# A change to a kernel

A Trainium2 kernel in raw Bass. Each change is traced through the code before it is run; then its result is given, and at the end why.

## The inputs

From the reference program:

~~~python
kernel_name = 'mk_cond_seq_d2_seqx_r8_97dd11'
~~~

The reference program's inputs, by name, type and shape:

~~~text
x: float32 [16, 128, 144]
cond_1152: float32 [16, 144]
L0_cond_W_qkv: float32 [144, 432]
L0_cond_b_qkv: float32 [432]
L0_cond_W_proj: float32 [144, 144]
L0_cond_b_proj: float32 [144]
L0_cond_W_fc1: float32 [144, 576]
L0_cond_b_fc1: float32 [576]
L0_cond_W_fc2: float32 [576, 144]
L0_cond_b_fc2: float32 [144]
L0_cond_W_ada: float32 [144, 864]
L0_cond_b_ada: float32 [864]
L1_cond_P: float32 [144, 64]
L1_cond_W: float32 [2016, 144]
L1_cond_b: float32 [2016]
~~~

## The kernel

This version passes the check below. Parts that the changes do not touch are left out, as marked.

~~~python
from contextlib import ExitStack
from math import factorial
import concourse.bass as bass
from concourse import mybir
ALU = mybir.AluOpType
ACT = mybir.ActivationFunctionType
AX = mybir.AxisListType
F32 = mybir.dt.float32
BF16 = mybir.dt.bfloat16
I32 = mybir.dt.int32
class Links:
    def __init__(self, eng, sem, apart=None):
        self.eng, self.sem, self.base, self.n, self.apart = eng, sem, 0, 0, apart
    def link(self, ins):
        self.n += 1
        ins.then_inc(self.sem, 1)
        wait(self.eng, self.sem, self.base + self.n, self.apart)
    def mark(self, ins):
        self.n += 1
        ins.then_inc(self.sem, 1)
        return self.n
    def need(self, mark):
        wait(self.eng, self.sem, self.base + mark, self.apart)
    def paired(self, body, per, first, loop_first, loop_last, last):
        for b in range(first, loop_first):
            body(b, b % 2)
        if loop_last < loop_first:
# ... lines 28 to 35 left out
        self.n += per * (loop_last - loop_first + 1)
        for b in range(loop_last + 1, last + 1):
            body(b, b % 2)
def wait(eng, sem, value, apart=None):
    if isinstance(value, int) and value <= 0:
        return
    eng.wait_ge(sem, value)
    if apart is not None and not isinstance(value, int):
        eng.sem_inc(apart, 1)
def adaln_block_then_rotation(nc, x, cond, W_qkv, b_qkv, W_proj, b_proj, W_fc1, b_fc1, W_fc2, b_fc2,
                              W_ada, b_ada, P, W, bvec, gates_dram, out):
    B, L, C = x.shape
    H = 16
    D = C // H
    FF = W_fc1.shape[1]
    RD = P.shape[1]
    NSK = W.shape[0]
    EPS = 1e-6
    SCALE = float(D) ** -0.5
    C1, C2 = 128, C - 128
    K2 = C2 + 1
    SL = 32
    NC = B // 2
    FK = FF // 128
    FR = FF - 128 * FK
    NQ = B // 4
    WP = 126
    WK = NSK // WP
    N_ID, N_FILL, N_STACK = 7, 11, 4
    VS, VO = 48, 16
    SQ = 4
    DEG = 12
    THETA = 1.58
    XSQ = 12
    assert B >= 12 and DEG == 12 and L == 128 and NSK == RD * (RD - 1) // 2 and WP * WK == NSK and B % 2 == 0
    with ExitStack() as ctx:
        def sb(name, shape, dt=F32):
            return ctx.enter_context(nc.sbuf_tensor(name, shape, dt))
        def sem(name):
            return ctx.enter_context(nc.semaphore(name))
        banks = ctx.enter_context(nc.psum_tensor("banks", [128, 8, 512], F32))
# ... lines 77 to 113 left out
        QT, QM = sb("QT", [128, 4, 128]), sb("QM", [128, 4, 128])
        KT = [sb(f"KT{p}", [128, 4, 128]) for p in range(3)]
        V = [sb(f"V{p}", [128, H, VS]) for p in range(3)]
        E = sb("E", [128, 2, 4, 2, 128])
        Osb = sb("Osb", [128, 256])
        rsum = sb("rsum", [128, H])
        ON = sb("ON", [128, C])
# ... lines 121 to 135 left out
        ET = sb("ET", [RD, 2, RD])
        PT = sb("PT", [RD, C])
        Z = sb("Z", [128, 3 * RD])
# ... lines 139 to 159 left out
        s_ldc, s_lda, s_ldb, s_ldq, s_ldp, s_ldm, s_ldP = (
            sem(n) for n in ("s_ldc", "s_lda", "s_ldb", "s_ldq", "s_ldp", "s_ldm", "s_ldP"))
        s_ldx = [sem(f"s_ldx{n}") for n in range(4)]
        s_ldw = [sem(f"s_ldw{n}") for n in range(4)]
        s_win, s_sP, k_pool, k_stack = sem("s_win"), sem("s_sP"), sem("k_pool"), sem("k_stack")
# ... lines 165 to 173 left out
        s_Bs, s_Np, s_N, s_ev, s_od, s_high, s_Y, s_X, s_Xp, s_xsp, s_xs, s_xd, s_R, s_Bm, s_fro = (
            sem(n) for n in ("s_Bs", "s_Np", "s_N", "s_ev", "s_od", "s_high", "s_Y", "s_X", "s_Xp", "s_xsp", "s_xs", "s_xd", "s_R", "s_Bm", "s_fro"))
        s_Gp, s_Z, s_var1, s_rstd1, s_var2, s_rstd2 = (
            sem(n) for n in ("s_Gp", "s_Z", "s_var1", "s_rstd1", "s_var2", "s_rstd2"))
        (s_xn, s_xnT, s_hT, s_qkv, s_stk, s_V, s_kT, s_KT, s_qT, s_QT, s_S, s_max, s_qmT, s_qz, s_QM, s_ST, s_E, s_pv, s_O, s_Ot,
         s_on, s_OnT, s_oT, s_proj, s_pr, s_x1, s_st1) = (
# ... lines 180 to 189 left out
        def main_bank(b):
            return bank[2] if b < 4 else bank[7]
        def rest_bank(b):
            return bank[3] if b < 4 else bank[6]
        s_rep, s_repP, s_mod2r = (sem(n) for n in ("s_rep", "s_repP", "s_mod2r"))
        def within(b, first, last):
            return not isinstance(b, int) or first <= b <= last
        def normalizing(b):
            return within(b, -2, B - 3)
        def prepares(b):
            return within(b, -1, B - 2)
        def scoring(b):
            return within(b, 0, B - 1)
        def weighing(b):
            return within(b, 1, B)
        def closing(b):
            return within(b, 2, B + 1)
        FIRST = 3
        STEPS = {}
# ... lines 209 to 213 left out
        def columns_left(k):
            return slice(k + 1, RD + k + 1), slice(2 * RD + k, 3 * RD)
        def only(b, step):
            return isinstance(b, int) and b == step
        ENTRIES, MATRIX, POWER, HALVES, ODD, SQUARE = 2, 5, 7, 10, 11, 12
        def power(b):
            return isinstance(b, int) and POWER <= b < POWER + 3
        def squaring(b):
            return isinstance(b, int) and SQUARE <= b < SQUARE + SQ
        def scored(n):
            return banks[:, 0:4, 0:256]
        block = ctx.enter_context(nc.Block())
        @block.sync
        def _(sp):
# ... lines 228 to 230 left out
            def load_x(n):
                sp.dma_start(x_all[:, 4 * n:4 * n + 4, :], xv[:, 4 * n:4 * n + 4, :]).then_inc(s_ldx[n], 16)
            load_x(0)
            for p in range(2):
# ... lines 235 to 270 left out
            def store(n):
                sp.wait_ge(m_out, n + 1)
                sp.dma_start(out[2 * n:2 * n + 2, :, :].rearrange("b t c -> t b c"),
                             x_all[:, 2 * n:2 * n + 2, :]).then_inc(s_out, 16)
            for n in range(B // 2):
                store(n)
            sp.wait_ge(s_out, 16 * (B // 2))
        @block.gpsimd
        def _(pool):
            lk = Links(pool, o_pool, s_apart[0])
            link = lk.link
            made = {}
            def make(ins, done):
                made[done] = made.get(done, 0) + 1
                ins.then_inc(done, 1)
                pool.wait_ge(done, made[done])
            def diagonal(t, own=slice(0, 128)):
                size = t.shape[1]
                make(nc.gpsimd.affine_select(out=t, in_=zeros[own, 0:size], compare_op=ALU.not_equal, fill=1.0,
                                             base=0, pattern=[[-1, size]], channel_multiplier=1), k_id)
            def below_diagonal(t, own, fill):
                make(nc.gpsimd.affine_select(out=t, in_=zeros[own, 0:RD], compare_op=ALU.is_ge, fill=fill,
                                             base=0, pattern=[[1, RD]], channel_multiplier=-1), k_id)
            lo, hi = slice(0, 64), slice(64, 128)
            make(nc.gpsimd.memset(zeros[:, :], 0.0), k_zero)
            make(nc.gpsimd.memset(wqkv2[:, :], 0.0), k_pad)
            make(nc.gpsimd.memset(wfc1b[:, :], 0.0), k_pad)
            diagonal(ident[:, :])
            for own in (lo, hi):
                diagonal(eye2[own, :], own)
            for own in (lo, hi):
                below_diagonal(negmask[own, :], own, -1.0)
            for own in (lo, hi):
                make(nc.gpsimd.affine_select(out=upper[own, :], in_=zeros[own, 0:RD], compare_op=ALU.is_ge, fill=1.0,
                                             base=0, pattern=[[-1, RD]], channel_multiplier=1), k_id)
            assert made[k_id] == N_ID
            for t, value in ((hT2, 1.0), (qstk[0], 0.0), (qstk[1], 0.0), (kstk, 0.0), (V[0], 0.0), (V[1], 0.0), (V[2], 0.0),
                             (wskT2, 0.0)):
                nc.gpsimd.memset(t[...], value).then_inc(k_pool, 1)
            pool.wait_ge(k_pool, 7)
            nc.gpsimd.memset(kstk[:, :, D:D + 1], 1.0).then_inc(k_stack, 1)
            for p in range(3):
                nc.gpsimd.memset(V[p][:, :, VO + D:VO + D + 1], 1.0).then_inc(k_stack, 1)
            def inverse_roots(first, last, seen, n, done):
                wait(pool, seen, n, s_apart[0])
                var = mv[:, first:last, 1:2].rearrange("p b a -> p (b a)")
                link(nc.gpsimd.tensor_scalar(rstd[:, first:last], var, EPS, None, ALU.add))
                nc.gpsimd.tensor_tensor(rstd[:, first:last], rstd[:, first:last], mhalf[:, first:last],
                                        ALU.pow).then_inc(done, 1)
            pool.wait_ge(k_fill, 3)
            inverse_roots(0, 4, s_var1, 1, s_rstd1)
            def square_root(k):
                wait(pool, s_Gstep, k + 1)
                at = slice(k, k + 1)
                link(nc.gpsimd.tensor_tensor(root[:, at], rec[:, at], mhalf[:, 0:1], ALU.pow))
                nc.gpsimd.tensor_tensor(nroot2[:, at], root[:, at], mtwo[:, :], ALU.mult).then_inc(s_root, 1)
            def masked_column(k):
                wait(pool, s_Bstep, k)
                nc.gpsimd.tensor_tensor(zm[:, :], Z[:, k + 2 * RD:k + 2 * RD + 1], negmask[:, k:k + 1],
                                        ALU.mult).then_inc(s_zm, 1)
            def column_cleared(b):
                pool.wait_ge(s_qmT, b + 1)
                nc.gpsimd.memset(qstk[b % 2][:, :, D:D + 1], 0.0).then_inc(s_qz, 1)
            def added(b):
                pool.wait_ge(s_pr, b + 1)
                nc.gpsimd.tensor_tensor(x_all[:, b, :], x_all[:, b, :], tmp[:, :], ALU.add).then_inc(s_x1, 1)
            def scales_of_U():
                pool.wait_ge(s_Bstep, RD - 1)
                nc.gpsimd.tensor_tensor(dG[:, :], Z[:, 0:RD], eye2[:, :], ALU.mult).then_inc(s_diag, 1)
                nc.gpsimd.tensor_tensor(dB[:, :], Z[:, 2 * RD:3 * RD], eye2[:, :], ALU.mult).then_inc(s_diag, 1)
                pool.wait_ge(s_dred, 2)
                link(nc.gpsimd.tensor_tensor(usc[:, 2:3], usc[:, 0:1], mhalf[:, 0:1], ALU.pow))
                link(nc.gpsimd.tensor_scalar(usc[:, 3:4], usc[:, 1:2], 0.0, -2.0, ALU.is_ge, ALU.mult))
                nc.gpsimd.tensor_scalar(usc[:, 0:1], usc[:, 3:4], 1.0, usc[:, 2:3], ALU.add, ALU.mult).then_inc(s_usc, 1)
            def attention(b):
                for q in range(4):
                    if q == 0 and within(b, 3, B + 1):
                        added(b - 3)
                    if STEPS.get((b, q), RD) < RD - 1:
                        square_root(STEPS[b, q])
                        masked_column(STEPS[b, q])
                    if q == 3 and 0 <= b < 3:
                        inverse_roots(4 * b + 4, 4 * b + 8, s_var1, b + 2, s_rstd1)
                    if q == 1 and b in (8, 12, 16):
                        inverse_roots(b - 8, b - 4, s_var2, b // 4 - 1, s_rstd2)
                    if q == 0 and within(b, 1, B - 2):
                        column_cleared(b - 1)
                    if q == 3 and b == B + 1:
                        added(B - 1)
                    if q == 1 and b == B:
                        scales_of_U()
            for k in range(FIRST):
                square_root(k)
                masked_column(k)
            for b in range(0, B + 2):
                attention(b)
            inverse_roots(B - 4, B, s_var2, 4, s_rstd2)
            pool.wait_ge(s_gld, 16)
            pool.wait_ge(s_ldm, 16 * (7 + 2 * FK))
            pool.wait_ge(s_R, 1)
            gb = Dm[:, :, :].rearrange("p c n -> p (c n)")[:, 0:C]
            for b in range(B):
                wait(pool, m_x1b, b)
                nc.gpsimd.tensor_tensor(gb, bfc2[:, :], gates[:, b, C:2 * C], ALU.mult).then_inc(m_gb, 1)
                pool.wait_ge(m_gb, b + 1)
                pool.wait_ge(m_xn, 2 * b + 2)
                nc.gpsimd.tensor_tensor(x_all[:, b, :], x_all[:, b, :], gb, ALU.add).then_inc(m_x1b, 1)
        @block.scalar
        def _(act):
            lk = Links(act, o_act)
            link = lk.link
            act.dma_start(wada1[:, :], W_ada[0:C1, :]).then_inc(s_lda, 16)
            act.dma_start(wada2[0:C2, :], W_ada[C1:C, :]).then_inc(s_lda, 16)
            act.dma_start(wada2[C2:K2, :], b_ada.rearrange("(a n) -> a n", a=1)).then_inc(s_lda, 16)
            act.wait_ge(s_ldc, 16)
            nc.scalar.activation(sexp[:, :], cond_sb[:, :], ACT.Exp, scale=-1.0).then_inc(s_sil, 1)
            act.dma_start(wqkv1[:, :], W_qkv[0:C1, :]).then_inc(s_ldq, 16)
            act.wait_ge(k_pad, 1)
            act.dma_start(wqkv2[0:C2, :], W_qkv[C1:C, :]).then_inc(s_ldq, 16)
            act.dma_start(wqkv2[C2:K2, :], b_qkv.rearrange("(a n) -> a n", a=1)).then_inc(s_ldq, 16)
            def generator_weights(n):
                act.wait_ge(s_wTp, n + 1)
                nc.scalar.activation(wskT1[:, 504 * n:504 * n + 504], bank[2 * (n % 2)][:, 0:504], ACT.Copy).then_inc(s_wTd1, 1)
            def evacuated(M, bk, seen, n, done):
                act.wait_ge(seen, n)
                nc.scalar.activation(M[:, :, :].rearrange("p c n -> p (c n)"), bank[bk][:, :], ACT.Copy).then_inc(done, 1)
            def generator_entries(n):
                act.wait_ge(s_vP, n + 1)
                nc.scalar.activation(v[:, 1 + 504 * n:505 + 504 * n], bank[5 - n % 2][0:B, 0:504], ACT.Copy).then_inc(s_v, 1)
            def modulated(b):
                act.wait_ge(s_xnT, b + 1)
                wait(act, s_qkv, b)
                for t, m, n in ((hT1[:, :], mod1, C1), (hT2[0:C2, :], mod2, C2)):
                    nc.scalar.activation(t, bank[4][0:n, (0 if n == C1 else 128):(128 if n == C1 else 256)], ACT.Identity,
                                         bias=m[:, 0, b:b + 1], scale=m[:, 1, b:b + 1]).then_inc(s_hT, 1)
            def modulated_main(b):
                act.wait_ge(m_xnT, b + 1)
                wait(act, m_fc1, b // 4 - 1)
                nc.scalar.activation(hT1q[b // 4 % 2][:, 128 * (b % 4):128 * (b % 4) + 128], main_bank(b)[:, 0:128], ACT.Identity,
                                     bias=mod1[:, 2, b:b + 1], scale=mod1[:, 3, b:b + 1]).then_inc(m_hT, 1)
            def keys_copied(b):
                act.wait_ge(s_kT, b + 1)
                wait(act, s_ST, 2 * b - 4)
                nc.scalar.activation(KT[b % 3][:, :, :].rearrange("p j t -> p (j t)"), bank[5], ACT.Copy).then_inc(s_KT, 1)
            def queries_copied(b):
                act.wait_ge(s_qT, b + 1)
                wait(act, s_S, 2 * b)
                nc.scalar.activation(QT[:, :, :].rearrange("p j t -> p (j t)"), bank[4], ACT.Copy).then_inc(s_QT, 1)
            def queries_again(b):
                act.wait_ge(s_qmT, b + 1)
                wait(act, s_ST, 2 * b)
                nc.scalar.activation(QM[:, :, :].rearrange("p j t -> p (j t)"), bank[5], ACT.Copy).then_inc(s_QM, 1)
            def stacked(b):
                act.wait_ge(s_qkv, b + 1)
                wait(act, s_qmT, b - 1)
                wait(act, s_kT, b)
                def per_head(which):
                    return bank[4][:, C * which:C * which + C].rearrange("p (h d) -> p h d", h=H)
                nc.scalar.activation(qstk[b % 2][:, :, 0:D], per_head(0), ACT.Copy, scale=SCALE).then_inc(s_stk, 1)
                nc.scalar.activation(kstk[:, :, 0:D], per_head(1), ACT.Copy).then_inc(s_stk, 1)
                wait(act, s_pv, 2 * b - 4)
                nc.scalar.activation(V[b % 3][:, :, VO:VO + D], per_head(2), ACT.Copy).then_inc(s_V, 1)
            def exponentials(b, g):
                act.wait_ge(s_ST, 2 * b + g + 1)
                wait(act, s_pv, 2 * b - 1 + g)
                nc.scalar.activation(E[:, g, :, :, :].rearrange("p r j t -> p r (j t)"), scored(g), ACT.Exp).then_inc(s_E, 1)
            def attention(b):
# ... lines 438 to 458 left out
                if power(b):
                    evacuated((N1, N2, N3)[b - POWER], 5, s_Np, b - POWER + 1, s_N)
                if squaring(b):
                    evacuated(Xm, 5, s_Xp, b - SQUARE + 1, s_X)
# ... lines 463 to 474 left out
            modulated(0)
            act.wait_ge(k_stack, N_STACK)
            stacked(0)
            keys_copied(0)
            queries_copied(0)
            for n in range(4):
                generator_weights(n)
            for b in range(0, B + 2):
                attention(b)
            def gelu(Q, k):
                if k == FK:
                    act.wait_ge(m_f4, Q + 1)
                    wait(act, m_fc2, 4 * (Q - 1))
                    nc.scalar.activation(gTl[Q % 2][:, :], bank[4][:, 0:256], ACT.Gelu_apprx_tanh).then_inc(m_gT, 1)
                else:
                    act.wait_ge(m_fc1, Q + 1)
                    nc.scalar.activation(gT[Q % 2][:, k, :], bank[k][:, :], ACT.Gelu_apprx_tanh).then_inc(m_gT, 1)
            def x2T_evacuated(Q):
                act.wait_ge(m_x2T, Q + 1)
                wait(act, m_z, Q)
                nc.scalar.activation(xT1q[:, :], bank[0][:, :], ACT.Copy).then_inc(m_xT, 1)
            def z_evacuated(Q):
                act.wait_ge(m_z, Q + 1)
                wait(act, m_rot, Q)
                nc.scalar.activation(zq[:, :], bank[2][:, 0:256], ACT.Copy).then_inc(m_zT, 1)
            for Q in range(NQ):
                for j in range(4):
                    if Q + 1 < NQ:
                        modulated_main(4 * Q + 4 + j)
                    if j == 0:
                        gelu(Q, FK)
                for k in range(FK):
                    gelu(Q, k)
            for Q in range(NQ):
                x2T_evacuated(Q)
                z_evacuated(Q)
        @block.vector
        def _(dve):
            lk = Links(dve, o_dve)
            link = lk.link
            TT, TS, STT = nc.vector.tensor_tensor, nc.vector.tensor_scalar, nc.vector.scalar_tensor_tensor
            def flat(t):
                return t[:, :, :].rearrange("p c n -> p (c n)")
            def fill(t, value):
                nc.vector.memset(t, value).then_inc(k_fill, 1)
            fill(sT2[:, :], 1.0)
            fill(mhalf[:, :], -0.5)
            fill(mtwo[:, :], -2.0)
            fill(v[:, 0:1], 0.0)
            fill(wfc2b[:, :, :], 0.0)
            fill(wproj2[:, :], 0.0)
            fill(ones[:, :], 1.0)
            fill(A0[:, :, :], 0.0)
            for p in range(2):
                fill(halves[64 * p:64 * p + 64, 0:128], 0.0)
            fill(oT2[:, :], 1.0)
            for i in range(XSQ):
                lk.mark(nc.vector.memset(limit[:, i:i + 1], 2 * (THETA * 2 ** (SQ + i)) ** 2))
                lk.mark(nc.vector.memset(halving[:, i:i + 1], 0.5 ** (i + 1)))
            dve.wait_ge(k_fill, N_FILL)
            for p in range(2):
                ins = nc.vector.memset(halves[64 * p:64 * p + 64, 64 * p:64 * p + 64], 1.0)
                lk.mark(ins) if p == 0 else link(ins)
            dve.wait_ge(s_sil, 1)
            link(TS(sexp[:, :], sexp[:, :], 1.0, None, ALU.add))
            link(nc.vector.reciprocal(sexp[:, :], sexp[:, :]))
            TT(sil[:, :], cond_sb[:, :], sexp[:, :], ALU.mult).then_inc(s_sil, 1)
            dve.wait_ge(s_sTp, 1)
            nc.vector.tensor_copy(sT1[:, :], bank[6][0:C1, 0:B]).then_inc(s_sT, 1)
            nc.vector.tensor_copy(sT2[0:C2, :], bank[6][0:C2, B:2 * B]).then_inc(s_sT, 1)
            def gram_copied():
                dve.wait_ge(k_id, N_ID)
                dve.wait_ge(s_Gp, 1)
                nc.vector.tensor_copy(Z[:, 0:RD], bank[7][:, 0:RD]).then_inc(s_Z, 1)
                nc.vector.tensor_copy(Z[:, 2 * RD:3 * RD], bank[7][:, RD:2 * RD]).then_inc(s_Z, 1)
                nc.vector.tensor_copy(Z[:, RD:2 * RD], eye2[:, :]).then_inc(s_Z, 1)
                nc.vector.tensor_copy(PT[:, :], bank[7][0:RD, 2 * RD:2 * RD + C]).then_inc(s_Z, 1)
            def moments(n):
                dve.wait_ge(s_ldx[n], 16)
                for b in range(4 * n, 4 * n + 4):
                    ins = nc.vector.bn_stats(stats[:, b, :], x_all[:, b, :])
                link(ins)
                for b in range(4 * n, 4 * n + 4):
                    ins = nc.vector.bn_aggr(mv[:, b, :], stats[:, b, :])
                ins.then_inc(s_var1, 1)
            def modulations(half, src):
                dve.wait_ge(s_adaP, half + 1)
                for m, n, o in ((mod1, C1, 0), (mod2, C2, 2 * B)):
                    nc.vector.tensor_copy(m[:, 2 * half, :], src[0:n, o:o + B]).then_inc(s_mod, 1)
                    TS(m[:, 2 * half + 1, :], src[0:n, o + B:o + 2 * B], 1.0, None, ALU.add).then_inc(s_mod, 1)
            def gates_copied():
                dve.wait_ge(s_adaP, 3)
                nc.vector.tensor_copy(gates_sb[:, :], bank[3][0:B, 128:128 + 2 * C]).then_inc(s_gsb, 1)
            def conditions_by_parity():
                dve.wait_ge(s_sT, 2)
                for to, t in ((sP1, sT1), (sP2, sT2)):
                    nc.vector.tensor_copy(to[:, :, :], t[:, :].rearrange("k (c p) -> k p c", p=2)).then_inc(s_sP, 1)
            def generator_weights(n):
                dve.wait_ge(s_wTp, n + 1)
                dve.wait_ge(k_pool, 8)
                nc.vector.tensor_copy(wskT2[0:C2, 504 * n:504 * n + 504],
                                      bank[1 + 2 * (n % 2)][0:C2, 0:504]).then_inc(s_wTd2, 1)
            def identities():
                link(nc.vector.tensor_copy(eye8[:, :, :], eye2[:, :].rearrange("p (a n) -> p a n", a=1).to_broadcast([128, 8, RD])))
            def triangles():
                dve.wait_ge(s_win, 16 * (RD - 1))
                TT(A0[:, :, :], A0[:, :, :], upper[:, :].rearrange("p (a n) -> p a n", a=1).to_broadcast([128, NC, RD]),
                   ALU.mult).then_inc(s_L, 1)
            def generator(part):
                if part == 0:
                    dve.wait_ge(s_LTp, 1)
                    TT(flat(Bm), bank[5], flat(A0), ALU.subtract).then_inc(s_Bm, 1)
                if part == 1:
                    dve.wait_ge(s_Bm, 1)
                    link(TT(flat(A0), flat(Bm), flat(Bm), ALU.mult))
                if part == 2:
                    nc.vector.tensor_reduce(rowsq[:, :], A0[:, :, :], AX.X, ALU.add).then_inc(s_rsq, 1)
            eye_c = eye2[:, :].rearrange("p (a n) -> p a n", a=1).to_broadcast([128, NC, RD])
            def scaled(part):
                def each(t):
                    return t[:, :].rearrange("p (a i) -> p a i", a=1).to_broadcast([128, NC, XSQ])
                if part == 0:
                    dve.wait_ge(s_frp, 1)
                    nc.vector.tensor_copy(fro[:, :], bank[5][:, 0:NC]).then_inc(s_fro, 1)
                    dve.wait_ge(s_fro, 1)
                    link(TT(over[:, :, :], fro[:, :].rearrange("p (c a) -> p c a", a=1).to_broadcast([128, NC, XSQ]),
                            each(limit), ALU.is_gt))
                if part == 1:
                    link(TT(over[:, :, :], over[:, :, :], each(halving), ALU.mult))
                    link(nc.vector.tensor_reduce(nsc[:, :], over[:, :, :], AX.X, ALU.add))
                if part == 2:
                    link(TS(nsc[:, :], nsc[:, :], -(0.5 ** SQ), 0.5 ** SQ, ALU.mult, ALU.add))
                    TT(Bm[:, :, :], Bm[:, :, :], nsc[:, :].rearrange("p (c a) -> p c a", a=1).to_broadcast([128, NC, RD]),
                       ALU.mult).then_inc(s_Bs, 1)
            def even(j):
                return (-1) ** j / factorial(2 * j)
            def odd(j):
                return (-1) ** j / factorial(2 * j + 1)
            def first_power(part):
                dve.wait_ge(s_N, 1)
                if part == 0:
                    STT(flat(evenL), flat(N1), even(1), flat(eye8), ALU.mult, ALU.add).then_inc(s_ev, 1)
                if part == 1:
                    STT(flat(oddL), flat(N1), odd(1), flat(eye8), ALU.mult, ALU.add).then_inc(s_od, 1)
                if part == 2:
                    STT(flat(evenH), flat(N1), even(4) / even(3), flat(eye8), ALU.mult, ALU.add).then_inc(s_ev, 1)
                if part == 3:
                    STT(flat(oddH), flat(N1), odd(4) / odd(3), flat(eye8), ALU.mult, ALU.add).then_inc(s_od, 1)
            def second_power(part):
                dve.wait_ge(s_N, 2)
                dve.wait_ge(s_ev, 2)
                dve.wait_ge(s_od, 2)
                if part == 0:
                    STT(flat(evenL), flat(N2), even(2), flat(evenL), ALU.mult, ALU.add).then_inc(s_ev, 1)
                if part == 1:
                    STT(flat(oddL), flat(N2), odd(2), flat(oddL), ALU.mult, ALU.add).then_inc(s_od, 1)
                if part == 2:
                    STT(flat(evenH), flat(N2), even(5) / even(3), flat(evenH), ALU.mult, ALU.add).then_inc(s_ev, 1)
                if part == 3:
                    STT(flat(oddH), flat(N2), odd(5) / odd(3), flat(oddH), ALU.mult, ALU.add).then_inc(s_od, 1)
            def third_power():
                dve.wait_ge(s_N, 3)
                dve.wait_ge(s_ev, 4)
                STT(flat(evenH), flat(N3), even(6) / even(3), flat(evenH), ALU.mult, ALU.add).then_inc(s_ev, 1)
            def halves_joined(part):
                dve.wait_ge(s_high, 1)
                dve.wait_ge(s_od, 4)
                if part == 0:
                    STT(flat(evenL), bank[5], even(3), flat(evenL), ALU.mult, ALU.add).then_inc(s_ev, 1)
                if part == 1:
                    STT(flat(oddL), bank[4], odd(3), flat(oddL), ALU.mult, ALU.add).then_inc(s_od, 1)
            def exponential(part):
                dve.wait_ge(s_high, 2)
                dve.wait_ge(s_ev, 6)
                if part == 0:
                    TT(flat(Ym), flat(evenL), bank[5], ALU.add).then_inc(s_Y, 1)
                if part == 1:
                    TT(flat(Xm), flat(evenL), bank[5], ALU.subtract).then_inc(s_X, 1)
            def replicas(part):
                if part == 0:
                    lk.mark(nc.vector.memset(xrq[:, :, :, :], 0.0))
                    link(nc.vector.memset(rep[:, :, :], 0.0))
                    return
                nc.vector.tensor_copy(rep[:, :, 0:C2], ident[0:C2, 0:C2].rearrange("p (a n) -> p a n", a=1)
                                      .to_broadcast([C2, FK, C2])).then_inc(s_rep, 1)
                nc.vector.tensor_reduce(onerow[:, :], ident[:, C2:128:32], AX.X, ALU.add).then_inc(s_rep, 1)
                for j in range(4):
                    ins = nc.vector.tensor_reduce(group[:, j:j + 1], ident[:, 32 * j + 32 - C2:32 * j + 32], AX.X, ALU.add)
                link(ins)
            def any_over(part):
                dve.wait_ge(s_rep, 2)
                dve.wait_ge(s_repP, 1)
                dve.wait_ge(s_anyp, 1)
                if part == 0:
                    TS(mod2r[:, 0, :], bank[4][:, 32:32 + B], onerow[:, :], None, ALU.add).then_inc(s_mod2r, 1)
                    nc.vector.tensor_copy(mod2r[:, 1, :], bank[4][:, 32 + B:32 + 2 * B]).then_inc(s_mod2r, 1)
                    return
                link(nc.vector.tensor_reduce(nsc[0:32, 0:1], bank[4][0:32, NC:2 * NC], AX.X, ALU.add))
                nc.vector.tensor_copy(flag[0:1, 0:1], nsc[0:1, 0:1]).then_inc(s_flag, 1)
# ... lines 674 to 696 left out
            def normalized(b):
                wait(dve, s_xnT, b)
                dve.wait_ge(s_rstd1, b // 4 + 1)
                TS(xn[:, :], x_all[:, b, :], mv[:, b, 0:1], rstd[:, b:b + 1], ALU.subtract, ALU.mult).then_inc(s_xn, 1)
            def normalized_again(b):
                wait(dve, m_xnT, b - 3)
                dve.wait_ge(s_rstd2, b // 4 + 1)
                TS(xnq[:, b % 4, :], x_all[:, b, 0:C1], mv[:, b, 0:1], rstd[:, b:b + 1],
                   ALU.subtract, ALU.mult).then_inc(m_xn, 1)
                TS(xrq[:, b % 4, :, 0:C2], x_all[:, b:b + 1, C1:C].to_broadcast([128, FK, C2]), mv[:, b, 0:1], rstd[:, b:b + 1],
                   ALU.subtract, ALU.mult).then_inc(m_xn, 1)
            def modulated_rest(b):
                dve.wait_ge(m_xnT, b + 1)
                wait(dve, m_fc1, b // 4 - 1)
                TS(hT2q[b // 4 % 2][:, 128 * (b % 4):128 * (b % 4) + 128], rest_bank(b)[:, 0:128], mod2r[:, 1, b:b + 1],
                   mod2r[:, 0, b:b + 1], ALU.mult, ALU.add).then_inc(m_h2, 1)
            def eliminations(k):
                G, B = k < RD - 1, k > 0
# ... lines 715 to 732 left out
                    got_pivot = lk.mark(STT(w[:, :], cB[:, :], root[:, j], bkk, ALU.add, ALU.subtract))
                if G:
                    lk.need(got_cG)
                    cols = columns_left(k)[0]
                    STT(Z[:, cols], bank[7][:, cols], cG[:, kk], Z[:, cols], ALU.mult, ALU.add).then_inc(s_Gstep, 1)
                if B:
                    lk.need(got_pivot)
                    link(nc.vector.reciprocal(w[:, :], w[:, :]))
                    link(STT(cB[:, :], c[:, :], w[:, :], cG[:, j], ALU.mult, ALU.add))
                    cols = columns_left(k)[1]
                    STT(Z[:, cols], bank[7][:, cols], cB[:, :], Z[:, cols], ALU.mult, ALU.add).then_inc(s_Bstep, 1)
            def gated(b):
                dve.wait_ge(s_proj, b + 1)
                wait(dve, s_x1, b)
                TT(tmp[:, :], bank[6][:, 256:256 + C], gates[:, b, 0:C], ALU.mult).then_inc(s_pr, 1)
            def statistics(b):
                dve.wait_ge(s_x1, b + 1)
                nc.vector.bn_stats(stats[:, b, :], x_all[:, b, :]).then_inc(s_st1, 1)
            def divided(b):
                dve.wait_ge(s_Ot, b + 1)
                wait(dve, s_OnT, b)
                slots = bank[7][:, 256:512].rearrange("p (h s) -> p h s", h=H)
                link(nc.vector.reciprocal(rsum[:, :].rearrange("p (h a) -> p h a", a=1), slots[:, :, D:D + 1]))
                TT(ON[:, :].rearrange("p (h d) -> p h d", h=H), slots[:, :, 0:D],
                   rsum[:, :].rearrange("p (h a) -> p h a", a=1).to_broadcast([128, H, D]), ALU.mult).then_inc(s_on, 1)
            def variances(first, last):
                dve.wait_ge(s_st1, last)
                for b in range(first, last):
                    ins = nc.vector.bn_aggr(mv[:, b, :], stats[:, b, :])
                ins.then_inc(s_var2, 1)
            def transposed_E():
                dve.wait_ge(s_ETp, 1)
                for p in range(2):
                    nc.vector.tensor_copy(ET[:, p, :], bank[4][0:RD, 512 - RD:512]).then_inc(s_ET, 1)
                dve.wait_ge(s_diag, 2)
                nc.vector.tensor_reduce(usc[:, 0:1], dG[:, :], AX.X, ALU.add).then_inc(s_dred, 1)
                nc.vector.tensor_reduce(usc[:, 1:2], dB[:, :], AX.X, ALU.add).then_inc(s_dred, 1)
            def scaled_UT():
                dve.wait_ge(s_UTp, 1)
                dve.wait_ge(s_usc, 1)
                TS(UT[:, :], bank[4][:, 0:C], usc[:, 0:1], None, ALU.mult).then_inc(s_UT, 1)
                TS(UTr[:, :, :], bank[4][0:RD, C - 32:C].rearrange("p (a n) -> p a n", a=1).to_broadcast([RD, 4, 32]),
                   usc[0:RD, 0:1], None, ALU.mult).then_inc(s_UT, 1)
            def U_copied():
                dve.wait_ge(s_Up, 1)
                nc.vector.tensor_copy(U1[:, :], bank[4][:, 0:RD]).then_inc(s_U, 1)
                for j in range(4):
                    TS(U2m[:, j, :], bank[4][:, RD:2 * RD], group[:, j:j + 1], None, ALU.mult).then_inc(s_U, 1)
            def maximum(b, g):
                dve.wait_ge(s_S, 2 * b + g + 1)
                wait(dve, s_qmT, b - 1)
                nc.vector.tensor_reduce(qstk[b % 2][:, 8 * g:8 * g + 8, D:D + 1].rearrange("p (j r) a -> p r (j a)", r=4),
                                        scored(g).rearrange("p r (j m) -> p r j m", j=2),
                                        AX.X, ALU.max, negate=True).then_inc(s_max, 1)
            def attention(b):
                for q in range(4):
                    if scoring(b) and q % 2 == 0:
                        maximum(b, q // 2)
                    if q == 2 and b == MATRIX:
                        generator(0)
                    if q == 2 and b == MATRIX + 1:
                        scaled(0)
                    if q == 2 and b == HALVES:
                        halves_joined(0)
                    if q == 2 and b == ODD:
                        exponential(0)
                        exponential(1)
                    if (b, q) in STEPS:
                        eliminations(STEPS[b, q])
                    if q == 1 and within(b, 3, B + 1):
                        statistics(b - 3)
                    if q == 1 and b == B + 1:
                        modulated_rest(0)
                    if q == 1 and closing(b):
                        divided(b - 2)
                    if q == 1 and b == B + 1:
                        modulated_rest(1)
                    if q == 2 and normalizing(b):
                        normalized(b + 2)
                    if q == 3 and b == B + 1:
                        modulated_rest(2)
                    if q == 3 and closing(b):
                        gated(b - 2)
                    if q == 3 and b == B + 1:
                        statistics(B - 1)
                    if q == 0 and b == B:
                        transposed_E()
                    if q == 1 and b == B:
                        scaled_UT()
                    if q == 3 and b == B:
                        U_copied()
                        dve.wait_ge(s_mod2r, 2)
                        for j in range(4):
                            normalized_again(j)
                    if q == 2 and b == B + 1:
                        more_squarings_then_R()
                    if q == 3 and b in (7, 11, 15):
                        variances(b - 7, b - 3)
                    if q == 3 and b == B + 1:
                        variances(B - 4, B)
                        modulated_rest(3)
                    if b == POWER + 1:
                        first_power(q)
                    if b == POWER + 2:
                        second_power(q)
                    if q == 0 and b == HALVES:
                        third_power()
                    if q == 3 and b == HALVES:
                        halves_joined(1)
                    if q == 1 and 0 <= b < 3:
                        moments(b + 1)
                    if q == 3 and b == 1:
                        identities()
                    if q == 2 and b == 2:
                        replicas(0)
                    if q == 3 and b == 2:
                        replicas(1)
                    if q == 3 and b == MATRIX - 1:
                        triangles()
                    if q == 3 and b == MATRIX:
                        generator(1)
                    if q == 0 and b == MATRIX + 1:
                        generator(2)
                    if q == 3 and b == MATRIX + 1:
                        scaled(1)
                    if q == 0 and b == POWER:
                        scaled(2)
                    if q >= 2 and b == POWER:
                        any_over(q - 2)
                    if q == 3 and b == 1:
                        dve.wait_ge(s_gld, 16)
            moments(0)
            modulations(0, bank[6])
            gram_copied()
            normalized(0)
            modulations(1, bank[3])
            eliminations(0)
            gates_copied()
            normalized(1)
            conditions_by_parity()
            generator_weights(0)
            eliminations(1)
            generator_weights(1)
            generator_weights(2)
            eliminations(2)
            generator_weights(3)
            for b in range(0, B + 2):
                attention(b)
            def products_evacuated():
                dve.wait_ge(s_Mp, 1)
                for n in range(4):
                    nc.vector.tensor_copy(M_all[:, 2 * n:2 * n + 2, :].rearrange("p s c -> p (s c)"),
                                          bank[n][:, 0:2 * C]).then_inc(s_M, 1)
            def x2_made(b):
                dve.wait_ge(m_fc2, b + 1)
                TT(tmp[:, :], bank[5 + b % 2][:, 0:C], gates[:, b, C:2 * C], ALU.mult).then_inc(m_tmp, 1)
                dve.wait_ge(m_tmp, b + 1)
                dve.wait_ge(m_x1b, b + 1)
                TT(x_all[:, b, :], tmp[:, :], x_all[:, b, :], ALU.add).then_inc(m_x2, 1)
                dve.wait_ge(m_x2, b + 1)
                nc.vector.tensor_copy(x2r[:, b // 4, b % 4, :], x_all[:, b, C - 32:C]).then_inc(m_x2r, 1)
            def x2T_rest_evacuated(Q):
                dve.wait_ge(m_x2T, Q + 1)
                wait(dve, m_z, Q)
                nc.vector.tensor_copy(xT2q[:, :], bank[1][:, 0:128]).then_inc(m_xT2, 1)
            def rotated_added(Q):
                dve.wait_ge(m_rot, Q + 1)
                for n in range(2):
                    two = x_all[:, 4 * Q + 2 * n:4 * Q + 2 * n + 2, :].rearrange("p b c -> p (b c)")
                    TT(two, two, bank[3 + n][:, 0:2 * C], ALU.add).then_inc(m_out, 1)
            products_evacuated()
            for Q in range(NQ):
                if Q + 1 < NQ:
                    if Q == 0:
                        for j in range(4):
                            normalized_again(4 + j)
                    for j in range(4):
                        modulated_rest(4 * Q + 4 + j)
                if Q + 2 < NQ:
                    for j in range(2):
                        normalized_again(4 * Q + 8 + j)
                for j in range(4):
                    if Q >= 1:
                        x2_made(4 * Q - 4 + j)
                    if Q + 2 < NQ and j < 2:
                        normalized_again(4 * Q + 10 + j)
            for j in range(4):
                x2_made(4 * NQ - 4 + j)
                if j == 0:
                    x2T_rest_evacuated(0)
                if j == 1:
                    x2T_rest_evacuated(1)
                if j == 2:
                    rotated_added(0)
                    x2T_rest_evacuated(2)
            rotated_added(1)
            x2T_rest_evacuated(3)
            rotated_added(2)
            rotated_added(3)
        @block.tensor
        def _(pe):
            mm = nc.tensor.matmul
            pe.wait_ge(k_id, N_ID)
            def twice(t):
                return t.rearrange("p a n -> p (a n)")
            def gram():
                pe.wait_ge(s_ldP, 64)
                mm(bank[7][:, 0:RD], twice(p1[:, :, :]), p1[:, 0, :], start=True, stop=False)
                mm(bank[7][:, 0:RD], twice(p2[:, :, :]), p2[:, 0, :], start=False, stop=True)
                mm(bank[7][:, RD:2 * RD], twice(p1[0:RD, :, :]), ident[0:RD, 0:RD], start=True, stop=True)
                mm(bank[7][0:RD, 2 * RD:2 * RD + C1], p1[:, 0, :], ident[:, :], start=True, stop=True)
                mm(bank[7][0:RD, 2 * RD + C1:2 * RD + C], p2[:, 0, :], ident[0:C2, 0:C2], start=True, stop=True).then_inc(s_Gp, 1)
# ... lines 945 to 959 left out
            def modulations(dst, kinds):
                pe.wait_ge(s_sT, 2)
                pe.wait_ge(s_lda, 48)
                for kind, col in enumerate(kinds):
                    for o, c0, n in ((0, 0, C1), (2 * B, C1, C2)):
                        cols = slice(col * C + c0, col * C + c0 + n)
                        to = dst[0:n, o + B * kind:o + B * kind + B]
                        mm(to, wada1[:, cols], sT1[:, :], start=True, stop=False)
                        ins = mm(to, wada2[:, cols], sT2[0:K2, :], start=False, stop=True)
                ins.then_inc(s_adaP, 1)
            def gate_rows():
                pe.wait_ge(s_mod, 8)
                for n, col in enumerate((2, 5)):
                    dst = bank[3][0:B, 128 + C * n:128 + C * n + C]
                    mm(dst, sT1[:, :], wada1[:, col * C:col * C + C], start=True, stop=False)
                    ins = mm(dst, sT2[0:K2, :], wada2[:, col * C:col * C + C], start=False, stop=True)
                ins.then_inc(s_adaP, 1)
            def generator_entries(n):
                dst = bank[5 - n % 2][0:B, 0:504]
                pe.wait_ge(s_sP, 2)
                mm(dst, sP1[:, :, :].rearrange("k p c -> k (p c)"), wskT1[:, 504 * n:504 * n + 504], start=True, stop=False)
                mm(dst, sP2[:, :, :].rearrange("k p c -> k (p c)"), wskT2[:, 504 * n:504 * n + 504], start=False, stop=True).then_inc(s_vP, 1)
            def both(c):
                for p in range(2):
                    yield slice(64 * p, 64 * p + 64), slice(RD * c, RD * c + RD)
            def product(bk, lhs, rhs):
                for c in range(NC):
                    for own, cols in both(c):
                        ins = mm(bank[bk][own, cols], lhs[own, c, :], rhs[own, c, :], start=True, stop=True)
                return ins
            def matrices_T(M, bk, done):
                for c in range(NC):
                    for own, cols in both(c):
                        ins = mm(bank[bk][own, cols], M[own, c, :], eye2[own, :], start=True, stop=True)
                ins.then_inc(done, 1)
            def powers(b):
                if b == POWER:
                    pe.wait_ge(s_Bs, 1)
                else:
                    pe.wait_ge(s_N, b - POWER)
                pe.wait_ge(s_KT, b + 2)
                product(5, *((Bm, Bm), (N1, N1), (N2, N1))[b - POWER]).then_inc(s_Np, 1)
            def high_halves(b):
                pe.wait_ge(s_N, 3)
                pe.wait_ge(s_ev, 5)
                pe.wait_ge(s_od, 4)
                pe.wait_ge(s_KT, b + 2)
                pe.wait_ge(s_QT, b + 2)
                product(4, N3, oddH)
                product(5, N3, evenH).then_inc(s_high, 1)
            def odd_part(b):
                pe.wait_ge(s_od, 5)
                pe.wait_ge(s_ev, 6)
                pe.wait_ge(s_KT, b + 2)
                product(5, Bm, oddL).then_inc(s_high, 1)
            def squared(b):
                pe.wait_ge(s_X, b - SQUARE + 1)
                pe.wait_ge(s_Y, b - SQUARE + 1)
                pe.wait_ge(s_KT, min(b + 2, B))
                pe.wait_ge(s_QT, min(b + 2, B))
                product(5, Ym, Xm)
                product(4, Xm, Ym).then_inc(s_Xp, 1)
            def norms(b):
                pe.wait_ge(s_rsq, 1)
                pe.wait_ge(s_KT, b + 2)
                mm(bank[5][:, 0:NC], halves[:, :], rowsq[:, :], start=True, stop=True).then_inc(s_frp, 1)
            def any_and_replicas(b):
                pe.wait_ge(s_Bs, 1)
                pe.wait_ge(s_QT, b + 2)
                pe.wait_ge(s_rep, 1)
                pe.wait_ge(s_mod, 4)
                mm(bank[4][:, 32:32 + 2 * B], rep[:, :, :].rearrange("p a n -> p (a n)"),
                   mod2[:, 2:4, :].rearrange("p k b -> p (k b)"), start=True, stop=True).then_inc(s_repP, 1)
                mm(bank[4][0:32, NC:2 * NC], ones[:, :], over[:, :, 0], start=True, stop=True).then_inc(s_anyp, 1)
            def generator_stage(b):
# ... lines 1035 to 1044 left out
                if b == MATRIX + 1:
                    norms(b)
                if b == POWER:
                    any_and_replicas(b)
                if power(b):
                    powers(b)
                if b == HALVES:
                    high_halves(b)
                if b == ODD:
# ... lines 1054 to 1056 left out
            def bank5_read(b):
# ... lines 1058 to 1064 left out
                if power(b):
                    pe.wait_ge(s_N, b - POWER + 1)
                if b == HALVES:
                    pe.wait_ge(s_ev, 6)
                if b == ODD:
# ... lines 1070 to 1073 left out
            def bank4_read(b):
                wait(pe, s_QT, min(b + 2, B))
                if 0 <= b < ENTRIES:
                    pe.wait_ge(s_v, 2 * b + 2)
                if b == POWER:
                    pe.wait_ge(s_mod2r, 2)
                    pe.wait_ge(s_flag, 1)
                if b == HALVES:
                    pe.wait_ge(s_od, 5)
                if squaring(b):
                    pe.wait_ge(s_Y, b - SQUARE + 2)
            def inputs_T(b):
                pe.wait_ge(s_xn, b + 1)
                pe.transpose(bank[4][:, 0:128], xn[:, 0:C1], ident[:, :])
                pe.transpose(bank[4][0:C2, 128:256], xn[:, C1:C], ident[:, :]).then_inc(s_xnT, 1)
            def transposed_again(b):
                pe.wait_ge(m_xn, 2 * b + 2)
                wait(pe, m_hT, b)
                wait(pe, m_h2, b)
                if b >= 12:
                    pe.wait_ge(m_tmp, b // 4 * 4 - 8)
                pe.transpose(main_bank(b)[:, 0:128], xnq[:, b % 4, :], ident[:, :])
                pe.transpose(rest_bank(b)[:, 0:128], xrq[:, b % 4, :, :].rearrange("p a n -> p (a n)"), ident[:, :]).then_inc(m_xnT, 1)
            def qkv(b):
                pe.wait_ge(s_hT, 2 * b + 2)
                mm(bank[4][:, 0:3 * C], hT1[:, :], wqkv1[:, :], start=True, stop=False)
                mm(bank[4][:, 0:3 * C], hT2[:, :], wqkv2[:, :], start=False, stop=True).then_inc(s_qkv, 1)
            def stack_T(dst, stack, done):
                for j in range(4):
                    ins = pe.transpose(dst[:, 128 * j:128 * j + 128], stack[:, 4 * j:4 * j + 4, :].rearrange("p h s -> p (h s)"),
                                       ident[:, :])
                ins.then_inc(done, 1)
            def keys_T(b):
                pe.wait_ge(s_stk, 2 * b + 2)
                wait(pe, s_QM, b - 1)
                stack_T(bank[5], kstk, s_kT)
            def queries_T(b):
                pe.wait_ge(s_stk, 2 * b + 2)
                pe.wait_ge(s_V, b + 1)
                wait(pe, s_qz, b - 1)
                stack_T(bank[4], qstk[b % 2], s_qT)
            def queries_again_T(b):
                pe.wait_ge(s_max, 2 * b + 2)
                stack_T(bank[5], qstk[b % 2], s_qmT)
# ... lines 1118 to 1141 left out
            def values(b, g):
# ... lines 1143 to 1149 left out
                for p in range(2):
                    for i in range(4):
                        own, cols = slice(32 * i, 32 * i + 32), slice(128 * g, 128 * g + 128)
                        first = VS * (8 * g + 2 * i + p) + (0 if p else VO)
                        ins = mm(bank[6][own, cols], weights[:, first:first + 32], E[:, g, 2 * (i % 2) + p, i // 2, :],
                                 start=(p == 0), stop=(p == 1))
                ins.then_inc(s_pv, 1)
            def heads_back(b):
                pe.wait_ge(s_O, b + 1)
                wait(pe, s_pr, b)
                for n in range(2):
                    cols = slice(128 * n, 128 * n + 128)
                    ins = pe.transpose(bank[7][:, 256 + 128 * n:384 + 128 * n], Osb[:, cols], ident[:, :])
                ins.then_inc(s_Ot, 1)
            def normalized_T(b):
                pe.wait_ge(s_on, b + 1)
                pe.transpose(bank[5][:, 0:128], ON[:, 0:C1], ident[:, :])
                pe.transpose(bank[5][0:C2, 128:256], ON[:, C1:C], ident[:, :]).then_inc(s_OnT, 1)
            def projection(b):
                pe.wait_ge(s_oT, 2 * b + 2)
                mm(bank[6][:, 256:256 + C], oT1[:, :], wproj1[:, :], start=True, stop=False)
                mm(bank[6][:, 256:256 + C], oT2[:, :], wproj2[:, :], start=False, stop=True).then_inc(s_proj, 1)
# ... lines 1172 to 1181 left out
            def rows_read(k):
                wait(pe, s_Gstep, min(k, RD - 1))
                wait(pe, s_Bstep, k - 1)
# ... lines 1185 to 1318 left out
            def fc1_main(Q, k):
                wait(pe, m_gT, 5 * Q - 3 + k)
                mm(bank[k][:, :], wfc1a[:, 128 * k:128 * k + 128], hT1q[Q % 2][:, :], start=True, stop=False)
            def fc1_rest(Q):
                for k in range(FK):
                    rows = slice(32 * k, 32 * k + K2)
                    ins = mm(bank[k][:, :], wfc1r[rows, :], hT2q[Q % 2][rows, :], start=False, stop=True)
                ins.then_inc(m_fc1, 1)
# ... lines 1327 to 1395 left out
def paired(eng, body, *steps):
    Links(eng, None).paired(body, 0, *steps)
_INS = ["x", "cond_1152", "L0_cond_W_qkv", "L0_cond_b_qkv", "L0_cond_W_proj", "L0_cond_b_proj", "L0_cond_W_fc1",
        "L0_cond_b_fc1", "L0_cond_W_fc2", "L0_cond_b_fc2", "L0_cond_W_ada", "L0_cond_b_ada", "L1_cond_P", "L1_cond_W",
        "L1_cond_b"]
def kernel(**inputs):
# ... lines 1402 to 1407 left out
    for name in _INS:
        a = _np.ascontiguousarray(inputs[name])
        arrays[f"in_{name}_dram"] = a
        args.append(nc.dram_tensor(f"in_{name}_dram", a.shape, _mybir.dt.from_np(a.dtype), kind="ExternalInput").ap())
    B, L, C = inputs["x"].shape
    args.append(nc.dram_tensor("gates_dram", (B, 2 * C), _mybir.dt.float32, kind="Internal").ap())
    args.append(nc.dram_tensor("out_dram", (B, L, C), _mybir.dt.float32, kind="ExternalOutput").ap())
# ... lines 1415 to 1418 left out
~~~

## The check

Each version is built for the chip and then run in the instruction-level simulator with its race detector on. The run must end, and the outputs must be finite and agree with the reference within bounds. A version can fail by a data race, a semaphore race, a deadlock, NaN or inf, wrong values, a read of memory that it has not written, or a refusal by the build. The simulator fills memory that was never written with NaN and refuses most reads of bytes that still belong to an earlier tile.

## Change 1, to the kernel above

~~~diff
--- before.py
+++ after.py
@@ -349,8 +349,8 @@
                     if STEPS.get((b, q), RD) < RD - 1:
                         square_root(STEPS[b, q])
                         masked_column(STEPS[b, q])
-                    if q == 3 and 0 <= b < 3:
-                        inverse_roots(4 * b + 4, 4 * b + 8, s_var1, b + 2, s_rstd1)
+                    if q == 3 and b in (1, 5, 9):
+                        inverse_roots(b + 3, b + 7, s_var1, b + 2, s_rstd1)
                     if q == 1 and b in (8, 12, 16):
                         inverse_roots(b - 8, b - 4, s_var2, b // 4 - 1, s_rstd2)
                     if q == 0 and within(b, 1, B - 2):
@@ -549,12 +549,12 @@
                 nc.vector.tensor_copy(Z[:, 2 * RD:3 * RD], bank[7][:, RD:2 * RD]).then_inc(s_Z, 1)
                 nc.vector.tensor_copy(Z[:, RD:2 * RD], eye2[:, :]).then_inc(s_Z, 1)
                 nc.vector.tensor_copy(PT[:, :], bank[7][0:RD, 2 * RD:2 * RD + C]).then_inc(s_Z, 1)
-            def moments(n):
-                dve.wait_ge(s_ldx[n], 16)
-                for b in range(4 * n, 4 * n + 4):
+            def moments(first, last):
+                dve.wait_ge(s_ldx[first // 4], 16)
+                for b in range(first, last):
                     ins = nc.vector.bn_stats(stats[:, b, :], x_all[:, b, :])
                 link(ins)
-                for b in range(4 * n, 4 * n + 4):
+                for b in range(first, last):
                     ins = nc.vector.bn_aggr(mv[:, b, :], stats[:, b, :])
                 ins.then_inc(s_var1, 1)
             def modulations(half, src):
@@ -807,6 +807,11 @@
                         divided(b - 2)
                     if q == 1 and b == B + 1:
                         modulated_rest(1)
+                    if q == 2 and b == POWER:
+                        any_over(0)
+                        any_over(1)
+                    if q == 2 and b == HALVES:
+                        halves_joined(1)
                     if q == 2 and normalizing(b):
                         normalized(b + 2)
                     if q == 3 and b == B + 1:
@@ -837,15 +842,15 @@
                         second_power(q)
                     if q == 0 and b == HALVES:
                         third_power()
-                    if q == 3 and b == HALVES:
-                        halves_joined(1)
-                    if q == 1 and 0 <= b < 3:
-                        moments(b + 1)
+                    if q == 3 and b < 2:
+                        moments(2 * b + 4, 2 * b + 6)
+                    if q == 3 and 2 <= b < 10:
+                        moments(b + 6, b + 7)
                     if q == 3 and b == 1:
                         identities()
-                    if q == 2 and b == 2:
+                    if q == 2 and b == 3:
                         replicas(0)
-                    if q == 3 and b == 2:
+                    if q == 2 and b == 4:
                         replicas(1)
                     if q == 3 and b == MATRIX - 1:
                         triangles()
@@ -857,11 +862,9 @@
                         scaled(1)
                     if q == 0 and b == POWER:
                         scaled(2)
-                    if q >= 2 and b == POWER:
-                        any_over(q - 2)
                     if q == 3 and b == 1:
                         dve.wait_ge(s_gld, 16)
-            moments(0)
+            moments(0, 4)
             modulations(0, bank[6])
             gram_copied()
             normalized(0)
~~~

### Trace

1. The hunks, in order.
 - Pool `attention`: the `s_var1` root batches move from (b=0,1,2; q=3) to (b=1,5,9; q=3), with ranges `b + 3..b + 7` and wait value `b + 2`. They touch `mv`, `rstd`, `s_var1`, `s_rstd1`.
 - DVE `moments(first, last)`: variable range, waits on `s_ldx[first // 4]`, touches `x_all`, `stats`, `mv`, and increments `s_var1` once per call.
 - DVE `attention`: `any_over(0)`, `any_over(1)` at (7,2) and `halves_joined(1)` at (10,2), all ahead of `normalized(b + 2)`. Bank 4, `mod2r`, `nsc`, `flag`, `oddL`.
 - DVE `attention`: moments at (b,3) for b=0..9; `replicas(0)` to (3,2), `replicas(1)` to (4,2). `xrq`, `rep`, `onerow`, `group`, `s_rep`.
 - The old `any_over` call is removed, and the first call becomes `moments(0, 4)`.

2. Size of B. Four `s_ldx` semaphores cover four batches each, and the last `inverse_roots(B - 4, B, s_var2, 4, ...)` follows batches at 8, 12, 16, so B=16. The moments calls are: prologue (0,4); b=0 gives (4,6); b=1 gives (6,8); b=2 gives (8,9); b=5 gives (11,12); b=9 gives (15,16). Every batch 0..15 is covered exactly once. The DMA semaphores are 4//4=1, 6//4=1, 8..11 → 2, 12..15 → 3, the right group each time.

3. Does `s_var1` reach the value that covers the batches the pool reads? The count is 1 after the prologue, 2 at b=0, 3 at b=1, 4 at b=2, 7 at b=5, 11 at b=9. Pool at b=1 asks for `inverse_roots(4, 8, s_var1, 3)`: count 3 means batches 6 and 7 are done. At b=5 it is (8,12) with 7: batch 11 is the seventh increment. At b=9 it is (12,16) with 11: batch 15 is the eleventh. All increments are on one engine's FIFO queue, attached to the last `bn_aggr`, so no other increment can satisfy a wait early. The pre-loop wait for 1 still means batches 0..3.

4. Does each reader see `s_rstd1` high enough? `normalized(b)` does `dve.wait_ge(s_rstd1, b // 4 + 1)`. Batch 4 is normalized at (2,2) and needs 2; the pool gives that at (1,3). Batch 8 at (6,2) needs 3, given at (5,3). Batch 12 at (10,2) needs 4, given at (9,3). Batches 2 and 3, at b=0 and b=1, need 1. Each producer precedes its consumer by whole program slots. The wait also orders the DVE read of `mv[:, b, 0:1]` behind the `bn_aggr` that wrote it, so the Trainium skill's warning about stale same-engine scalar reads (VectorE page) is met.

5. Can the later pool waits form a cycle? Pool at (5,3) stalls until DVE's (5,3) moments. Ahead of them DVE runs `gated(3)`, which waits on `s_x1` 3, and that comes from `added(2)` at pool (5,0), already past. Any `eliminations` at (5,3) need pool results; their exact waits are partly left out, but `square_root`/`masked_column` for the same slot stand before `inverse_roots` in the pool and themselves wait on that step's DVE results. For b=9, `gated(7)` needs `s_x1` 7, from `added(6)` at pool (9,0). For b=1, nothing is gated, and moments precede the `s_gld` wait.
 On the PE side, `queries_T` of batch n waits on `s_qz` n−1. Taking it one batch ahead in the slot, batch 6 at slot 5 needs 5, from `column_cleared(4)` at pool (5,0), before the stall. No backward dependency is found in the printed lines.

6. Could the delayed moments see modified x or clobber second-pass statistics? `added(b)` runs on the pool at b+3 (batch 15 at B+1), after `gated`'s `s_pr`. Batch 8 has moments at 2 and is added at 11; batch 15 has moments at 9 and is added at 17. Since `gated(b)` follows the moments in the same queue, the write is ordered after them.
 `statistics(8)` rewrites `stats[:, 8]` at 11, long after its moments at 2. `variances(0, 4)` at (7,3) touches `mv` 0..3 while moments(13,14) touches `mv` 13. `variances(4, 8)` at (11,3) comes after the pool's read of 4..8 at (1,3), ordered through `s_rstd1`. `rstd` 0..3 is overwritten at pool (8,1); its first-pass readers ended at b=1 and precede `variances(0, 4)`, which the pool waits for.

7. Inside a short moments call, is `bn_aggr` after `bn_stats`? `link(ins)` increments and waits on the last `bn_stats`; the queue is strict FIFO, so for (4,6) both are complete. For a single batch, `ins` is defined. `Links` counts at emission, so reordering calls keeps each own wait consistent.

8. Does `any_over` ahead of `normalized(9)` deadlock? It waits on `s_rep` 2 (now from (4,2), three slots earlier), `s_repP` 1 and `s_anyp` 1. PE's `any_and_replicas(7)` waits on `s_Bs` 1, from `scaled(2)` at (7,0); `s_QT` 9, which needs batch 8, normalized at (6,2); `s_rep` 1; and `s_mod` 4. None asks for batch 9. Could PE have to run `inputs_T(9)` first? `generator_stage` and PE's `attention` are partly left out. `bank4_read(7)` waits on `s_mod2r` 2 and `s_flag` 1, which guards a bank 4 rewrite, and `inputs_T` rewrites bank 4 columns 0:256, overlapping `32:32 + 2 * B`; that puts `inputs_T(9)` behind `any_over` rather than ahead.

9. Is anything else lost by that move? Both parts wait on the same semaphores, and part 0 already waited on `s_anyp`. `nsc` is overwritten in part 1 after `scaled(2)` read it at (7,0); `s_Bs`, fired on that read's completion, is upstream of `s_anyp`, so the order holds. The `link` keeps the `flag` copy behind the reduce.

10. `halves_joined(1)` at (10,2) waits on `s_high` 1 and `s_od` 4, exactly what part 0 waited on just before. `s_high` is incremented by the bank 5 product, issued after the bank 4 product; the Trainium skill states that matmuls complete in program order, so bank 4 is complete too. `s_od` becomes 5, which `bank4_read` at HALVES waits for before the next use of bank 4, and this occurs earlier than before. `oddL` is written in place after `s_od` 4.

11. Replicas: `replicas(0)` ends in a `link`, and its memsets at (3,2) precede the copy into `rep` at (4,2). `rep` is read by PE at b=7 after `s_rep` 1; `onerow` at (7,2) after `s_rep` 2; `group` in `U_copied` at b=16; `xrq` from (16,3). No printed reader falls before the new writes. The declarations are left out.

12. Weighing. Counts, ranges, bank 4 hand-off and slot order all close. The riskiest access is `any_over` reading bank 4 before batch 9 is normalized; it is closed by `any_and_replicas` needing only `s_QT` 9 and by `bank4_read`'s `s_flag` wait. What remains is the left-out PE ordering. The forecast is a pass.

Verdict before the run: it passes the check (chance of passing: 90 in 100).

### Result

The version passed the check. It also gave the right result on a Trainium2 chip.

## Why change 1 passed

A near version deadlocked:

~~~text
DeadlockException: Deadlock detected!
simulate(): machine quiescent with 35 timeline(s) still parked — deadlock:
  core 0 I-1848: parked on SemWait { wait: SyncWait { sync_type: semaphore, id: 200, ant_name: Some("s_zm"), wait_mode: sem_ge_imm, wait_value: Some(12), wait_reg: None }, receive_overhead_ns: 7 }
  core 0 I-220: parked on SemWait { wait: SyncWait { sync_type: semaphore, id: 234, ant_name: Some("m_out"), wait_mode: sem_ge_imm, wait_value: Some(1), wait_reg: None }, receive_overhead_ns: 0 }
[cut]
~~~

From that version to this one:

~~~diff
--- before.py
+++ after.py
@@ -351,5 +351,5 @@
                         masked_column(STEPS[b, q])
                     if q == 3 and b in (1, 5, 9):
-                        inverse_roots(b + 3, b + 7, s_var1, b + 4, s_rstd1)
+                        inverse_roots(b + 3, b + 7, s_var1, b + 2, s_rstd1)
                     if q == 1 and b in (8, 12, 16):
                         inverse_roots(b - 8, b - 4, s_var2, b // 4 - 1, s_rstd2)
~~~

The place most easily broken is the Pool's wait on a count that now rises once per `moments` call, in calls of unequal size. DVE brings `s_var1` to 1 before the loop, to 2, 3, 4 in b=0, 1, 2, to 7 in b=5 and to 11 in b=9, its total. `inverse_roots(b + 3, b + 7, s_var1, b + 2, s_rstd1)` asks for 3, 7 and 11 at b=1, 5, 9: exactly the increments that close batches 7, 11 and 15. DVE supplies each in that same slot, before `normalized` of batch 4, 8 or 12 needs `s_rstd1`.

The near version asked for `b + 4`: 5, 9 and 13. At (1,3) the Pool then waits for 5, which DVE posts only at (3,3), while DVE needs later Pool work first. The message shows a wait on `s_zm` for 12; in the printed lines only the Pool's `masked_column` raises `s_zm`. Likely this is DVE at a step whose `masked_column` stands behind the stalled Pool wait, since the `STEPS` table and that wait line are left out. Even without it, `normalized(4)` at (2,2) needs `s_rstd1` 2 from the stalled call, and 13 exceeds the total of 11. `m_out` is a downstream wait. The rule comes from the code: an in-order engine must not wait for an increment that the other engine posts only after consuming the waiter's later results.

The trace in hindsight. The forecast was right. Step 3 decided it: its counts 3, 7 and 11 recount correctly, and step 4 ties them to `normalized`. One false phrase, in step 12: "`any_and_replicas` needing only `s_QT` 9"; it also waits for `s_Bs` 1, `s_rep` 1 and `s_mod` 4, as step 8 had listed. Step 5's placing of `queries_T` one batch ahead and its `eliminations` waits, and step 8's place of `inputs_T(9)` in the PE stream, rested on left-out lines. The pass settles that no deadlock or race arose there in the simulator; the chip run separately gave the right result.

To carry over. When a batch of work is cut into pieces that each increment a semaphore, recount the semaphore at each consumer's slot: unless other waits already cover the read, the wait must name the increment that closes the last item read or a later one, and the producer must reach the one it names before needing anything the waiter issues later.
